# A change to a kernel

A Trainium2 kernel in raw Bass. Each change is traced through the code before it is run; then its result is given, and at the end why.

## The inputs

From the reference program:

~~~python
kernel_name = 'mk_perceiver_d1_seqx_r2_f409d2'
~~~

The reference program's inputs, by name, type and shape:

~~~text
x: float32 [32, 32, 1024]
ctx_2048: float32 [32, 257, 1024]
mask_BxS2_bk0: bool [32, 257]
L0_attn_Wq: float32 [1024, 1024]
L0_attn_Wk: float32 [1024, 1024]
L0_attn_Wv: float32 [1024, 1024]
L0_attn_Wo: float32 [1024, 1024]
L0_ffn_w_gate: float32 [4096, 1024]
L0_ffn_w_up: float32 [4096, 1024]
L0_ffn_w_down: float32 [1024, 4096]
~~~

## The kernel

This version passes the check below. Parts that the changes do not touch are left out, as marked.

~~~python
from contextlib import ExitStack
import concourse.bass as bass
from concourse import mybir
ALU = mybir.AluOpType
ACT = mybir.ActivationFunctionType
AX = mybir.AxisListType
F32 = mybir.dt.float32
F32R = mybir.dt.float32r
U8 = mybir.dt.uint8
P = 128
B, S, D, M = 32, 32, 1024, 257
MB = M // P * P
MT = MB // P
NT = B * S // P
BT = P // S
KD = D // P
HALF = 512
UNIT = 2048
H, DK = 16, 64
HG = 4
NG = H // HG
FT = HG * DK // P
DH = 4096
NC = DH // 256
SLOTS = 4
BIG = 1e30
CAUSAL_FILL = -3e38
EPS = 1e-5
RING = 3
KP = KD // 2
SC, PT, RO = 4, 5, 6
ATT_PAIRS = 4 * NG
ATT_USES = ATT_PAIRS // SLOTS
FFN_SLOTS = 3
BLK = 512
# ... lines 36 to 42 stand in the diff
    stack = ExitStack()
    with stack:
        offsets = {}
        def sb(where, name, shape, dt=F32):
            offsets[name] = nc.sbuf_base
            return where.enter_context(nc.sbuf_tensor(name, shape, dt))
        def sb_at(name, over, at, shape, dt=F32):
            return nc.alloc_sbuf_tensor_at(name, shape, dt, offset=offsets[over] + at)
        def sem(name):
            return stack.enter_context(nc.semaphore(name))
        x = sb(stack, "x", [P, NT, D])
        xn = [sb(stack, f"xn{i}", [P, D]) for i in range(2)]
        ident = sb(stack, "ident", [P, P])
        causal = sb(stack, "causal", [P, S])
        stats = sb(stack, "stats", [P, 2, 6])
        stats_next = sb(stack, "stats_next", [P, 2, 6])
        mean_var = sb(stack, "mean_var", [P, NT, 2])
        rstd = sb(stack, "rstd", [P, NT, 1])
        mean_var_next = sb(stack, "mean_var_next", [P, 2])
        var_next = sb(stack, "var_next", [P, 1])
        rstd_next = sb(stack, "rstd_next", [P, 1])
        shift = sb(stack, "shift", [P, NT, 1])
        minus_half = sb(stack, "minus_half", [P, NT])
        raw = [sb(stack, "raw0", [P, UNIT])]
        w_hi = [sb(stack, "w_hi0", [P, UNIT], F32R)]
        w_lo = [sb(stack, "w_lo0", [P, UNIT], F32R)]
        a = ExitStack()
        ctx0 = sb(a, "ctx0", [P, BT, 2, MT, HALF])
        ctx2 = sb(a, "ctx2", [P, BT, 2, MT, HALF])
        cT = [sb(a, f"cT{i}", [P, BT, 2, MB + 2]) for i in range(RING)]
        ctx1 = sb(a, "ctx1", [P, BT, 2, MT, HALF])
        ctx = [ctx0, ctx1, ctx2]
        xt = sb(a, "xt", [P, KD, P])
        pT = sb(a, "pT", [P, MT, P])
        ext_row = [sb(a, f"ext_row{i}", [P, D]) for i in range(2)]
        extT = sb(a, "extT", [P, KD, B])
        mask = sb(a, "mask", [P, NT, M], U8)
# ... lines 80 to 89 left out
        xT_hi = [None, sb(stack, "xT_hi1", [P, KD, HALF], F32R)]
        xT_lo = [None, sb(stack, "xT_lo1", [P, KD, HALF], F32R)]
        xT_hi[0] = sb(stack, "xT_hi0", [P, KD, HALF], F32R)
        xT_lo[0] = sb(stack, "xT_lo0", [P, KD, HALF], F32R)
# ... lines 94 to 115 left out
        K4 = 4 * HALF
# ... lines 117 to 134 left out
        ps = stack.enter_context(nc.psum_tensor("ps", [P, 8, HALF], F32))
# ... lines 136 to 182 left out
        k_kept = sem("k_kept")
        v_kept = sem("v_kept")
        att_done = sem("att_done")
        att_read = sem("att_read")
        att_top_ready = sem("att_top_ready")
        att_exp = sem("att_exp")
        att_turned = sem("att_turned")
        z_zero = sem("z_zero")
        pv_done = sem("pv_done")
        oT_hi_done = sem("oT_hi_done")
        oT_ready = sem("oT_ready")
        wo_done = sem("wo_done")
        wo_free = sem("wo_free")
        gate_split = sem("gate_split")
        gu_done = sem("gu_done")
        silu_done = sem("silu_done")
        h_done = sem("h_done")
        h_hi_done = sem("h_hi_done")
        h_ready = sem("h_ready")
        down_done = sem("down_done")
        down_added = sem("down_added")
        t_raw = sem("t_raw")
        t_hi_done = sem("t_hi_done")
        t_own = sem("t_own")
        t_ready = sem("t_ready")
        blk_full = [sem(f"blk_full{i}") for i in range(RAW_SLOTS)]
        sum_done = sem("sum_done")
        block_hi = sem("block_hi")
        block_lo = sem("block_lo")
        product_done = sem("product_done")
        part_kept = sem("part_kept")
        up_added = sem("up_added")
        c_done = sem("c_done")
        gate_silu = sem("gate_silu")
        hid_summed = sem("hid_summed")
        hid_diff = sem("hid_diff")
        hid_hi = sem("hid_hi")
# ... lines 220 to 225 stand in the diff
            return xn[1][:, half * HALF:(half + 1) * HALF]
        block = stack.enter_context(nc.Block())
        def by_act(c):
            return 2 if c % KP == 2 else 3
        def by_pe(c):
            return (c // KP, c % KP) not in LOADED
        def turned_before(c):
            return sum(by_pe(i) for i in range(c))
        def act_before(c):
            return sum(by_act(i) for i in range(c) if by_pe(i))
        def dve_before(c):
            return turned_before(c) * BT - act_before(c)
        ROW_BANKS = (6, 6, 0, 2, 6, 2, 6, 2)
        LAST_READOUT = 0
        def next_bank(t):
            return RO if t < NT - 1 else 2
        def row_buffer(t):
            return xn[0 if t and t % 2 == 0 else 1]
        TURN_BANKS = (2, 2, 2, 2, 2, 2, 2, 6)
        TURN_AFTER = (None, 0, 1, 2, 3, 4, 5, None)
        Q_BANKS = (0, 1, 4, 5)
        K_BANKS = (2, 3, 6, 7)
        HEADS = slice(0, FT * P)
        WITH_SCORES = (None, None, 0, 1, 3, 4, 5, 6)
        UNIT_BANKS = (0, 2, 0, 1, 0, 3, 2)
        UNIT_STARTS = (True, True, False, True, False, True, False)
        PARTS = ((0, 0), (1, 1), (1, 0), (0, 1))
        Y = 4
        X = 0
        DOWN_BANKS = (X, Y, X, Y, X, Y, X)
        DOWN_STARTS = (True, True, False, True, False, False, False)
        ADD_TO = ((0, 0), (0, 0), (0, 1), (1, 1), (1, 1), (0, 1), (1, 0))
        ADDED_TWICE = {1: 0, 4: 3, 5: 2}
        def part_of_x(place, q):
# ... lines 260 to 266 stand in the diff
            return (15 + 2 * k) % BLOCK_SLOTS
        def raw_of(unit, i):
            return (4 * unit + i) % RAW_SLOTS
        def raw_count(c, unit, i):
            return ((c - 1) * 2 + (1 + (4 * unit + i) // RAW_SLOTS)) * 16
        def hidden(tensor, part):
            i, j = part
            return tensor[:, i, j * HALF:(j + 1) * HALF]
        FIRST_HIDDEN = (0, 2, 1, 3)
        def token_tile(halves, t):
            return halves[t // 4][:, :, t % 4 * P:(t % 4 + 1) * P]
        @block.sync
        def _(sync):
            def context(t, h, b):
                return sync.dma_start(ctx[t % RING][:, b, h, :, :], ctx_in[(t * 2 + h) * BT + b])
            def tile(t):
                sync.dma_start(x[:, t, :], x_in[:, t, :]).then_inc(x_full[t % 4], 16)
                for h in range(2):
                    for b in range(BT):
                        context(t, h, b).then_inc(ctx_full[t % RING][h], 16)
            def loaded(t):
                for j in range(KP):
                    if (t, j) in LOADED:
                        c = t * KP + j
                        sync.wait_ge(scores_done, c - RING + 1)
                        n = LOADED.index((t, j))
                        sync.dma_start(cT[c % RING][:, :, :, :], turned_in[n]).then_inc(turned_full[n], 16)
            def extra_rows(t):
                sync.dma_start(ext_row[t % 2][:, :], ext_in[t]).then_inc(ext_full[t % 2], 16)
            for b in range(BT):
                context(0, 0, b).then_inc(first_full[0][b], 16)
                if b == 0:
                    sync.dma_start(x[:, 0, :], x_in[:, 0, :]).then_inc(x_full[0], 16)
            for b in range(BT):
                context(0, 1, b).then_inc(first_full[1][b], 16)
            tile(1)
            extra_rows(0)
# ... lines 304 to 337 left out
            def second_blocks(c):
                sync.wait_ge(sum_done, (c - 1) * 12 + 3)
                blocks(c, 6, 7)
                sync.wait_ge(block_lo, (c - 1) * WB + 5)
                blocks(c, 7, 8)
                sync.wait_ge(block_lo, (c - 1) * WB + 6)
                blocks(c, 8, 9)
                sync.wait_ge(sum_done, (c - 1) * 12 + 4)
                blocks(c, 9, 10)
                sync.wait_ge(sum_done, (c - 1) * 12 + 7)
                blocks(c, 10, 11)
                sync.wait_ge(block_lo, (c - 1) * WB + 12)
                blocks(c, 11, 12)
            sync.wait_ge(wo_done, NG * NT * 2)
            blocks(1, 0, 3)
            sync.wait_ge(h_ready, 4)
            blocks(1, 3, 4)
            sync.wait_ge(down_done, FIRST_ADDS)
            blocks(1, 4, 6)
            second_blocks(1)
            with sync.Fori(2, NC) as c:
                sync.wait_ge(block_lo, (c - 2) * WB + 13)
                blocks(c, 0, 1)
                sync.wait_ge(sum_done, (c - 2) * 12 + 8)
                blocks(c, 1, 2)
                sync.wait_ge(sum_done, (c - 2) * 12 + 9)
                blocks(c, 2, 3)
                sync.wait_ge(block_lo, (c - 2) * WB + 19)
                blocks(c, 3, 4)
                sync.wait_ge(block_lo, (c - 2) * WB + 20)
                blocks(c, 4, 5)
                sync.wait_ge(sum_done, (c - 2) * 12 + 12)
                blocks(c, 5, 6)
                second_blocks(c)
            for place in (1, 4, 5, 6):
                half, col = ADD_TO[place]
# ... lines 374 to 380 stand in the diff
        def _(pool):
            pool.memset(ident[:, :], 0.0).then_inc(const_done, 1)
            pool.memset(causal[:, :], 0.0).then_inc(const_done, 1)
            pool.memset(minus_half[:, :], -0.5).then_inc(const_done, 1)
            pool.wait_ge(const_done, 3)
            pool.affine_select(out=ident[:, :], in_=ident[:, :], compare_op=ALU.not_equal, fill=1.0,
                               base=0, pattern=[[-1, P]], channel_multiplier=1).then_inc(const_done, 1)
            for b in range(BT):
                q = slice(b * S, (b + 1) * S)
                pool.wait_ge(const_done, 4 + b)
                pool.affine_select(out=causal[q, :], in_=causal[q, :], compare_op=ALU.is_ge,
                                   fill=CAUSAL_FILL, base=0, pattern=[[-1, S]],
                                   channel_multiplier=1).then_inc(const_done, 1)
            def next_scale(t):
                pool.wait_ge(next_var_ready, t + 1)
                pool.tensor_tensor(rstd_next[:, :], var_next[:, :], minus_half[:, 0:1], ALU.pow)\
                    .then_inc(next_scale_ready, 1)
            def scales(n, t):
                count = (n - 1) * NT + t + 1
                pool.wait_ge(var_ready, count)
                pool.tensor_tensor(rstd[:, t, :], mean_var[:, t, 1:2], minus_half[:, 0:1], ALU.pow)\
                    .then_inc(pow_done, 1)
                pool.wait_ge(pow_done, count)
                pool.tensor_tensor(shift[:, t, :], mean_var[:, t, 0:1], rstd[:, t, :], ALU.mult)\
                    .then_inc(mean_scaled, 1)
                pool.wait_ge(mean_scaled, count)
                pool.tensor_scalar(shift[:, t, :], shift[:, t, :], -1.0, 1.0, ALU.mult, ALU.mult)\
                    .then_inc(scale_ready, 1)
            def weights(slot, pair, wslot):
                pool.wait_ge(hi_done, pair + 1)
                pool.tensor_tensor(w_lo[wslot][:, :], raw[slot][:, :], w_hi[wslot][:, :].bitcast(F32),
                                   ALU.subtract).then_inc(split_done[slot], 1)
            def ext_columns(t, j):
                c = t * KP + j
                if not by_pe(c):
                    return
# ... lines 417 to 422 left out
            def first_queries(parts):
                pool.wait_ge(hi_done, 1)
                for part in parts:
                    cols = slice(part * HALF, (part + 1) * HALF)
                    ins = pool.tensor_tensor(w_lo[0][:, cols], raw[0][:, cols],
                                             w_hi[0][:, cols].bitcast(F32), ALU.subtract)
                    if part == 3:
                        ins.then_inc(split_done[0], 1)
            def add_extra(t):
                pool.wait_ge(ext_weighted, t + 1)
                for half in range(2):
                    cols = slice(half * HALF, (half + 1) * HALF)
                    ins = pool.tensor_tensor(x[:, t, cols], x[:, t, cols], ext_row[t % 2][:, cols], ALU.add)
# ... lines 436 to 442 left out
            for t in range(NT):
# ... lines 444 to 455 left out
                elif t + 1 < NT:
# ... lines 457 to 472 left out
            def first_gate(parts):
                for part in parts:
                    cols = slice(part * HALF, (part + 1) * HALF)
                    ins = pool.tensor_tensor(w_lo[0][:, cols], raw[0][:, cols],
                                             w_hi[0][:, cols].bitcast(F32), ALU.subtract)
                    if part < 3:
# ... lines 479 to 503 left out
            def unit(c, u):
# ... lines 505 to 509 left out
                combine(s_sum, a21, a22, ALU.add)
# ... lines 511 to 550 left out
            A11, A12, A21, A22 = [hidden(hid, part) for part in ((0, 0), (1, 0), (0, 1), (1, 1))]
            pool.wait_ge(h_ready, 4)
            with pool.Fori(1, NC) as c:
# ... lines 554 to 558 left out
        def _(act):
# ... lines 560 to 583 left out
            def row_normalise(t):
# ... lines 585 to 587 left out
                elif t == 2:
                    act.wait_ge(next_psum, NT)
                elif t > 2:
# ... lines 591 to 657 left out
            def keep_queries(g, j):
                act.wait_ge(q_done, g * 4 + (j + 1))
                act.activation(qT[:, j % 2, (j // 2) * HALF:(j // 2 + 1) * HALF],
# ... lines 661 to 706 left out
                    act.wait_ge(wo_done, (g + 1) * (NT * 2))
                    pair_split(g, 5)
            keep_queries(0, 0)
            keep_queries(0, 1)
            with act.Fori(0, NG - 1) as g:
                group(g)
            group(NG - 1, last=True)
            turned_hi(2, NT - 3)
            normalise(2, NT - 2)
            act.wait_ge(wo_done, NG * NT * 2)
            pair_split(NG - 1, 5)
            weights(2, ATT_USES, 2)
            turned_hi(2, NT - 2)
            normalise(2, NT - 1)
            turned_hi(2, NT - 1)
            def first_hidden(n):
                k, half = n // 2, n % 2
                count = FIRST_HIDDEN.index(n) + 1
                act.wait_ge(gu_done, count)
                act.activation(sg(half), ps[:, 2 * n, :], ACT.Silu).then_inc(silu_done, 1)
                act.wait_ge(h_done, count)
                act.activation(h_hi[:, k, half * HALF:(half + 1) * HALF], gf(half), ACT.Copy)\
                    .then_inc(h_hi_done, 1)
            def turned_sum_hi(n, dst, src):
                act.wait_ge(t_raw, n)
                act.activation(dst, src, ACT.Copy).then_inc(t_hi_done, 1)
            def block_high(c, n):
                u, place = n // 7, n % 7
                whole = {0: 0, 1: 3, 5: 2} if u == 2 else {0: 0, 3: 3, 5: 2}
                if place in whole:
                    src = blk[raw_of(u, whole[place])]
                    act.wait_ge(blk_full[raw_of(u, whole[place])], raw_count(c, u, whole[place]))
                else:
                    src = blk[raw_of(u, 1)] if place == 4 else t_sum if u == 2 and place != 3 else s_sum
                    done = {3: 1, 2: 2, 4: 3, 6: 4}[place] if u == 2 else {1: 1, 2: 2, 4: 3, 6: 4}[place]
                    act.wait_ge(sum_done, (c - 1) * 12 + (4 * u + done))
                act.activation(b_hi[w_slot(n)][:, :], src[:, :], ACT.Copy).then_inc(block_hi, 1)
# ... lines 744 to 750 stand in the diff
                if k in (2, 3):
                    act.wait_ge(hid_summed, (c - 1) * 2 + {2: 2, 3: 1}[k])
                elif k in (4, 5):
                    act.wait_ge(hid_diff, (c - 1) * 2 + (k - 3))
                else:
                    act.wait_ge(c_done, (c - 1) * 8 + {0: 5, 1: 7, 6: 6}[k])
                act.activation(b_hi[h_slot(k)][:, :], src, ACT.Copy).then_inc(hid_hi, 1)
            def keep(c, u, i):
                act.wait_ge(product_done, (c - 1) * PRODUCTS + (7 * u + 2 * i + 1))
                if u == 1:
                    act.wait_ge(c_done, (c - 1) * 8 + (1, 4, 3)[i])
                act.activation(kept[i][:, :], ps[:, Y, :], ACT.Copy).then_inc(part_kept, 1)
            def gate_part(c, i):
                act.wait_ge(c_done, (c - 1) * 8 + (i + 1))
                here = hidden(hid, PARTS[i])
                act.activation(here, here, ACT.Silu).then_inc(gate_silu, 1)
            def chunk(c, last=False):
                keep(c, 0, 0)
                block_high(c, 6)
                after_product(c, 0)
                block_high(c, 7)
                keep(c, 0, 1)
                after_product(c, 2)
                block_high(c, 8)
                gate_part(c, 0)
                keep(c, 0, 2)
                after_product(c, 4)
                block_high(c, 9)
                block_high(c, 10)
                block_high(c, 11)
                gate_part(c, 1)
                gate_part(c, 2)
                after_product(c, 6)
                block_high(c, 12)
                gate_part(c, 3)
                block_high(c, 13)
# ... lines 787 to 830 left out
            act.wait_ge(down_done, FIRST_ADDS)
            block_high(1, 4)
            block_high(1, 5)
            with act.Fori(1, NC - 1) as c:
                chunk(c)
            chunk(NC - 1, last=True)
        @block.tensor
        def _(pe):
# ... lines 839 to 842 left out
            def turn(src, banks):
                for k in range(KD):
                    mm = pe.transpose(ps[:, banks + k // 4, (k % 4) * P:(k % 4 + 1) * P],
                                      src[:, k * P:(k + 1) * P], ident[:, :])
                return mm
            def next_turn(t):
# ... lines 849 to 852 left out
                elif t > 1:
                    pe.wait_ge(readout_free, t - 1)
                turn(xn[0], next_bank(t)).then_inc(next_psum, 1)
            def context(t, j):
# ... lines 857 to 862 left out
                for b in range(BT):
# ... lines 864 to 874 left out
                    for e in range(2):
                        at = (2 * j + e) % 4 * P
                        for m in range(MT):
                            mm = pe.transpose(ps[:, b, e * MB + m * P:e * MB + (m + 1) * P],
                                              ctx[t % RING][:, b, j // 2, m, at:at + P], ident[:, :])
                    mm.then_inc(c_psum, 1)
            def scores_of(t, j):
# ... lines 882 to 893 left out
                for e in range(2):
                    k = 2 * j + e
                    for b in range(BT):
                        q = slice(b * S, (b + 1) * S)
                        mm = pe.matmul(ps[q, SC, 0:M], xt[:, k, q], cT[c % RING][:, b, e, 0:M],
                                       start=(k == 0), stop=(k == KD - 1))
                mm.then_inc(scores_done, 1)
            def probabilities(t):
                pe.wait_ge(exp_done, t + 1)
                for m in range(MT):
                    mm = pe.transpose(ps[:, PT, m * P:(m + 1) * P], prob[:, m * P:(m + 1) * P], ident[:, :])
                mm.then_inc(pt_psum, 1)
            def readout(t):
# ... lines 907 to 916 left out
                for h in range(2):
                    for m in range(MT):
                        for b in range(BT):
                            q = slice(b * S, (b + 1) * S)
                            mm = pe.matmul(ps[q, bank + h, :], pT[:, m, q], ctx[t % RING][:, b, h, m, :],
                                           start=(m == 0), stop=(m == MT - 1), skip_group_check=True)
                mm.then_inc(readout_done, 1)
            def turn_rows(t):
# ... lines 925 to 927 left out
                elif t < 4:
# ... lines 929 to 979 left out
            def tokens(k, at, n):
                half, at = at // HALF, at % HALF
                return xT_hi[half][:, k, at:at + n], xT_lo[half][:, k, at:at + n]
            def scores(g, st):
                for h in range(HG):
                    r = slice((h % 2) * DK, (h % 2 + 1) * DK)
                    mm = pe.matmul(ps[:, h % 2, (h // 2) * P:(h // 2 + 1) * P],
                                   qT[r, h // 2, st * P:(st + 1) * P],
                                   kT[r, h // 2, st * P:(st + 1) * P], start=True, stop=True)
                mm.then_inc(att_done, 1)
            def job(bank, pair, j, slices=range(KD), at=0, n=HALF):
                for k in slices:
                    mm = three(ps[:, bank, at:at + n], stationary(pair % 2, j % 2, k),
                               tokens(k, (j // 2) * HALF + at, n), start=(k == 0), stop=(k == KD - 1))
                return mm
            def group(g, last=False):
# ... lines 996 to 1003 left out
                def values(t):
                    W = HG * DK
# ... lines 1006 to 1009 left out
                    for k in range(KD):
                        mm = three(ps[:, 5, 0:W], tokens(k, t * P, P),
                                   (w_hi[0][:, k * W:(k + 1) * W], w_lo[0][:, k * W:(k + 1) * W]),
                                   start=(k == 0), stop=(k == KD - 1))
                    mm.then_inc(v_done, 1)
                def attend(t):
# ... lines 1016 to 1020 left out
                    for h in range(HG):
                        r = slice((h % 2) * DK, (h % 2 + 1) * DK)
                        mm = pe.matmul(ps[r, 4, (h // 2) * P:(h // 2 + 1) * P], v[:, t, h * DK:(h + 1) * DK],
                                       att_z[t % 2][:, (h % 2) * 2 + h // 2, :], start=True, stop=True)
                    mm.then_inc(pv_done, 1)
                def project(t):
# ... lines 1027 to 1029 left out
                    for half in range(2):
                        pe.wait_ge(wo_free, g * 16 + (2 * t + half + 1))
                        for f in range(FT):
                            at = f * D + half * HALF
                            mm = three(ps[:, 6 + half, :], (oT_hi[t % 2][:, f, :], oT_lo[t % 2][:, f, :]),
                                       (w_hi[1][:, at:at + HALF], w_lo[1][:, at:at + HALF]),
                                       start=(f == 0), stop=(f == FT - 1))
                        mm.then_inc(wo_done, 1)
# ... lines 1038 to 1089 left out
            def gate_up(c, k, half, first=False):
                n = 2 * k + half
                if not first:
                    pe.wait_ge(down_added, (c - 1) * 16 + (8 + 2 * n + 2))
                for u in range(2):
                    mm = job(2 * n + u, k, 2 * half + u)
                mm.then_inc(gu_done, 1)
            def down(c):
                pe.wait_ge(split_done[2], c + (ATT_USES + 1))
                for i in range(2 * NT):
# ... lines 1100 to 1106 left out
                    else:
                        pe.wait_ge(down_added, c * 16 + (i - 7))
                    for k in range(2):
                        at = k * D + half * HALF
                        mm = three(ps[:, i % 8, :],
                                   (h_hi[:, k, t * P:(t + 1) * P], h_lo[:, k, t * P:(t + 1) * P]),
                                   (w_hi[2][:, at:at + HALF], w_lo[2][:, at:at + HALF]),
                                   start=(k == 0), stop=(k == 1))
                    mm.then_inc(down_done, 1)
            pe.wait_ge(split_done[1], ATT_USES + 1)
            job(4, 1, 0)
            pe.wait_ge(wo_free, NG * NT * 2 + 2)
            norm_tile(2, NT - 1)
            job(5, 1, 1).then_inc(gu_done, 1)
            pe.wait_ge(xt_ready, 2 * NT)
            for k in range(2):
                gate_up(0, k, 1, first=True)
            down(0)
            TOKENS = ((xT_hi[0], xT_lo[0], 0), (xT_hi[1], xT_lo[1], 0), (w_hi[0], w_lo[0], None),
                      (xT_hi[0], xT_lo[0], 4), (t3_hi, t3_lo, None), (w_hi[1], w_lo[1], None),
                      (xT_hi[1], xT_lo[1], 4))
            TURNED = (0, 2, 3, 0, 1, 4, 0)
            def token_side(place, s):
                hi, lo, first = TOKENS[place]
                if first is None:
                    return hi[:, s * HALF:(s + 1) * HALF], lo[:, s * HALF:(s + 1) * HALF]
                return hi[:, first + s, :], lo[:, first + s, :]
            def unit(c, u):
                for place in range(7):
                    n = 7 * u + place
                    slot, bank = w_slot(n), Y + UNIT_BANKS[place]
                    pe.wait_ge(block_lo, (c - 1) * WB + (n + 1))
                    if TURNED[place]:
                        pe.wait_ge(t_ready, TURNED[place])
                    if place == 0 and u == 0:
                        pe.wait_ge(down_added, added(c - 1, 5, 0))
                    if place == 0 and u == 1:
                        pe.wait_ge(part_kept, (c - 1) * 6 + 3)
# ... lines 1145 to 1151 stand in the diff
                        pe.wait_ge(part_kept, (c - 1) * 6 + (3 * u + place // 2))
                    if place == 6:
                        if u == 0:
                            pe.wait_ge(c_done, (c - 1) * 8 + 2)
                        else:
                            pe.wait_ge(up_added, (c - 1) * 4 + 2)
                    for s in range(4):
                        stat = (b_hi[slot][:, s * P:(s + 1) * P], b_lo[slot][:, s * P:(s + 1) * P])
                        moving = token_side(place, s)
                        first = UNIT_STARTS[place] and s == 0
                        for m, (a, b) in enumerate(((0, 0), (0, 1), (1, 0))):
                            mm = pe.matmul(ps[:, bank, :], stat[a], moving[b], start=first and m == 0,
                                           stop=(s == 3 and m == 2), skip_group_check=True)
                    mm.then_inc(product_done, 1)
            def down_unit(c):
                for place in range(7):
                    w, h = w_slot(14 + place), h_slot(place)
                    pe.wait_ge(block_lo, (c - 1) * WB + (15 + place))
                    if place < 4:
                        pe.wait_ge(hid_lo, (c - 1) * 4 + (place + 1))
                    else:
                        pe.wait_ge(hid_lo_late, (c - 1) * 3 + (place - 3))
                    if place == 1:
                        pe.wait_ge(c_done, c * 8)
                    for i in range(4):
                        if i % 2 == 0 and place != 1:
                            pe.wait_ge(down_added, added(c, place - 2, i // 2) if place else added(c - 1, 6, i // 2))
                        stat = [part[:, i * P:(i + 1) * P] for part in (b_hi[h], b_lo[h])]
                        moving = b_hi[w][:, :], b_lo[w][:, :]
                        for m, (a, b) in enumerate(((0, 0), (0, 1), (1, 0))):
                            mm = pe.matmul(ps[:, DOWN_BANKS[place] + i, :], stat[a], moving[b],
                                           start=DOWN_STARTS[place] and m == 0, stop=m == 2,
# ... lines 1184 to 1189 stand in the diff
                down_unit(c)
        @block.vector
        def _(dve):
            marks = [0]
            def noted(ins):
                marks[0] += 1
                ins.then_inc(dve_first, 1)
            def noted_wait():
                dve.wait_ge(dve_first, marks[0])
            def both_stats(dst, t):
                for half in range(2):
                    ins = dve.bn_stats(dst[:, half, :], x[:, t, half * HALF:(half + 1) * HALF])
                return ins
            def next_stats(t):
                dve.wait_ge(x_full[t % 4], (t // 4 + 1) * 16)
                noted(both_stats(stats_next, t))
                noted_wait()
                noted(dve.bn_aggr(mean_var_next[:, :], stats_next[:, :, :]))
                noted_wait()
                dve.tensor_scalar(var_next[:, :], mean_var_next[:, 1:2], EPS, None, ALU.add)\
                    .then_inc(next_var_ready, 1)
            def next_normalise(t):
                dve.wait_ge(next_scale_ready, t + 1)
                if t:
                    dve.wait_ge(next_psum, t)
                dve.tensor_scalar(xn[0][:, :], x[:, t, :], mean_var_next[:, 0:1], rstd_next[:, :],
                                  ALU.subtract, ALU.mult).then_inc(next_ready, 1)
            def next_turned(t):
                dve.wait_ge(next_psum, t + 1)
                dve.tensor_copy(flat(xt[:, 4:8, :]), ps[:, next_bank(t) + 1, :]).then_inc(next_dve_done, 1)
            def context(t, j):
                c = t * KP + j
                if not by_pe(c):
                    return
                for b in range(by_act(c), BT):
                    dve.wait_ge(c_psum, turned_before(c) * BT + b + 1)
                    dve.tensor_copy(cT[c % RING][:, b, :, 0:MB], ps[:, b, :].rearrange("p (e m) -> p e m", e=2))\
                        .then_inc(c_dve_done, 1)
            def fills(t):
# ... lines 1229 to 1231 left out
                noted(dve.tensor_scalar(fill[:, :], mask[:, t, :], BIG, -BIG, ALU.mult, ALU.add))
            def softmax(t):
# ... lines 1234 to 1239 left out
                noted(dve.tensor_tensor(sc_sb[:, :], sc_sb[:, :], fill[:, :], ALU.add))
# ... lines 1241 to 1251 left out
            def add_readout(t):
# ... lines 1253 to 1256 left out
                for half in range(2):
                    part = x[:, t, half * HALF:(half + 1) * HALF]
                    ins = dve.scalar_tensor_tensor(out=part, in0=ps[:, bank + half, :],
                                                   scalar=inv_valid[:, 0:1], in1=part, op0=ALU.mult,
                                                   op1=ALU.add)
                ins.then_inc(readout_free, 1)
            def row_stats(t):
# ... lines 1264 to 1268 left out
                dve.tensor_scalar(mean_var[:, t, 1:2], mean_var[:, t, 1:2], EPS, None, ALU.add)\
# ... lines 1270 to 1323 left out
            def tile_stats(t):
# ... lines 1325 to 1328 left out
                dve.tensor_scalar(mean_var[:, t, 1:2], mean_var[:, t, 1:2], EPS, None, ALU.add)\
# ... lines 1330 to 1335 left out
            def add_projected(g, t):
                for half in range(2):
                    dve.wait_ge(wo_done, g * 16 + (2 * t + half + 1))
                    part = x[:, t, half * HALF:(half + 1) * HALF]
                    dve.tensor_tensor(part, ps[:, 6 + half, :], part, ALU.add).then_inc(wo_free, 1)
            def group(g, last=False):
                for j in range(2 * FT):
                    dve.wait_ge(k_done, g * 4 + (j + 1))
                    dve.tensor_copy(kT[:, j % 2, (j // 2) * HALF:(j // 2 + 1) * HALF], ps[:, K_BANKS[j], :])\
                        .then_inc(k_kept, 1)
                def mask_scores(st):
                    two = st % 2
                    dve.wait_ge(att_done, g * 8 + (st + 1))
                    for b in range(BT):
                        q = slice(b * S, (b + 1) * S)
                        src = ps[q, 0:2, 0:2 * P].rearrange("p e (h k) -> p e h k", h=2)
                        ins = dve.tensor_tensor(
                            att[two][q, :, :, :], src[:, :, :, b * S:(b + 1) * S],
                            causal[q, :].unsqueeze(1).unsqueeze(1).broadcast_to([S, 2, 2, S]), ALU.add)
# ... lines 1355 to 1416 left out
                        heads_lo(NT - 1)
                    if st >= 2:
                        if st != NT - 1:
                            add_projected(g, st - 2)
                        if st == NT + 1:
                            dve.wait_ge(hi_done, ATT_PAIRS + 2)
                            dve.tensor_tensor(w_lo[1][:, :], raw[1][:, :], w_hi[1][:, :].bitcast(F32),
                                              ALU.subtract).then_inc(split_done[1], 1)
                        dve.wait_ge(wo_free, g * 16 + 2 * st)
                        tile_stats(st - 2)
            dve.wait_ge(z_zero, 2)
            dve.wait_ge(const_done, 4 + BT)
            start = own[0]
            base = at.base
            with dve.Fori(0, NG - 1) as g:
                at.base = g * GROUP_MARKS + base
                group(g)
                assert own[0] - start == GROUP_MARKS, own[0] - start
            at.base = base + GROUP_MARKS * (NG - 2)
            group(NG - 1, True)
            turned_lo(2, NT - 2)
            turned_lo(2, NT - 1)
            def first_hidden(n):
                k, half = n // 2, n % 2
                cols = slice(half * HALF, (half + 1) * HALF)
                dve.wait_ge(silu_done, FIRST_HIDDEN.index(n) + 1)
                if n >= 2:
                    dve.wait_ge(h_ready, FIRST_HIDDEN.index(n - 2) + 1)
                dve.tensor_tensor(gf(half), sg(half), ps[:, 2 * n + 1, :], ALU.mult).then_inc(h_done, 1)
            def first_hidden_lo(n):
                k, half = n // 2, n % 2
                cols = slice(half * HALF, (half + 1) * HALF)
                dve.wait_ge(h_hi_done, FIRST_HIDDEN.index(n) + 1)
                dve.tensor_tensor(h_lo[:, k, cols], gf(half), h_hi[:, k, cols].bitcast(F32),
                                  ALU.subtract).then_inc(h_ready, 1)
            def first_add(first, last):
                for i in range(first, last):
# ... lines 1454 to 1460 stand in the diff
                        flat(xT_lo[half][:, inputs[j], :]).bitcast(F32))
            b11, b21 = b_side(0, 0), b_side(0, 1)
            b12, b22 = b_side(1, 0), b_side(1, 1)
            step = [0]
            def combine(dst, one, other, op, raw=False):
                ins = dve.tensor_tensor(dst, one, other, op)
                if raw:
                    ins.then_inc(t_raw, 1)
                else:
                    ins.then_inc(t_own, 1)
                    step[0] += 1
            def combined():
                dve.wait_ge(t_own, step[0])
            def turned_sum_lo(n, dst, src, high):
                dve.wait_ge(t_hi_done, n)
                dve.tensor_tensor(dst, src, high.bitcast(F32), ALU.subtract).then_inc(t_ready, 1)
            first_hidden(0)
            dve.wait_ge(split_done[0], ATT_USES + 1)
            combine(raw[0][:, :], b22[0], b12[0], ALU.subtract)
            first_hidden_lo(0)
            first_hidden(2)
            combine(raw[1][:, :], b22[1], b12[1], ALU.subtract)
            first_hidden_lo(2)
            combined()
            combine(raw[1][:, :], raw[1][:, :], raw[0][:, :], ALU.add, raw=True)
            dve.wait_ge(split_done[3], ATT_USES)
            combine(t1_raw[:, :], b12[0], b11[0], ALU.subtract)
            dve.wait_ge(gu_done, 3)
            dve.wait_ge(t_raw, 1)
            combine(t2_raw[:, :], raw[1][:, :], b11[0], ALU.add)
            first_hidden(1)
            turned_sum_lo(1, t3_lo[:, :], raw[1][:, :], t3_hi[:, :])
            first_hidden_lo(1)
            combined()
            combine(t1_raw[:, :], t1_raw[:, :], b12[1], ALU.add)
            combined()
            combine(t1_raw[:, :], t1_raw[:, :], b11[1], ALU.subtract, raw=True)
            combine(t2_raw[:, :], t2_raw[:, :], b11[1], ALU.add, raw=True)
            first_hidden(3)
            dve.wait_ge(t_raw, 3)
            combine(t4_raw[:, :], b21[0], t2_raw[:, :], ALU.subtract)
            first_hidden_lo(3)
            turned_sum_lo(2, flat(xT_lo[1][:, 0:4, :]), t1_raw[:, :], flat(xT_hi[1][:, 0:4, :]))
            first_add(0, 5)
            turned_sum_lo(3, w_lo[0][:, :], t2_raw[:, :], w_hi[0][:, :])
            first_add(5, 10)
            combined()
            combine(t4_raw[:, :], t4_raw[:, :], b21[1], ALU.add, raw=True)
            first_add(10, 16)
            turned_sum_lo(4, w_lo[1][:, :], t4_raw[:, :], w_hi[1][:, :])
            SUM_OF = ((1, 0, 1), (2, 2, 0), (3, 2, 3), (2, 1, 2))
            def gather(c, u, i):
                bank, k, to = SUM_OF[i]
                if i == 1:
                    dve.wait_ge(part_kept, (c - 1) * 6 + (3 * u + 3))
                else:
                    dve.wait_ge(product_done, (c - 1) * PRODUCTS + (7 * u + i + 4))
                if u == 0:
                    dve.tensor_tensor(hidden(hid, PARTS[i]), ps[:, Y + bank, :], kept[k][:, :], ALU.add)\
                        .then_inc(c_done, 1)
                else:
                    dve.tensor_tensor(ps[:, Y + to, :], ps[:, Y + bank, :], kept[k][:, :], ALU.add)\
                        .then_inc(up_added, 1)
                    dve.wait_ge(up_added, (c - 1) * 4 + (i + 1))
                    dve.wait_ge(gate_silu, (c - 1) * 4 + (i + 1))
                    here = hidden(hid, PARTS[i])
                    dve.tensor_tensor(here, ps[:, Y + to, :], here, ALU.mult).then_inc(c_done, 1)
            def combine_hidden(dst, one, other, op):
                dve.tensor_tensor(dst, one, other, op).then_inc(hid_summed, 1)
            def low(c, k):
                src = (A11, A12, h_sum[1][:, :], h_sum[0][:, :])[k]
                dve.wait_ge(hid_hi, (c - 1) * HB + (k + 1))
# ... lines 1533 to 1539 stand in the diff
                bank = DOWN_BANKS[place] + 2 * q
                part = part_of_x(place, q)
                dve.tensor_tensor(part, ps[:, bank:bank + 2, :], part, ALU.add).then_inc(down_added, 1)
            A11, A12, A21, A22 = [hidden(hid, part) for part in ((0, 0), (1, 0), (0, 1), (1, 1))]
            with dve.Fori(1, NC) as c:
                for i in range(4):
                    gather(c, 0, i)
                gather(c, 1, 0)
                gather(c, 1, 1)
                low(c, 0)
                gather(c, 1, 2)
                low(c, 1)
                gather(c, 1, 3)
                dve.wait_ge(c_done, c * 8)
                combine_hidden(h_sum[0][:, :], A21, A22, ALU.add)
                dve.wait_ge(hid_summed, (c - 1) * 2 + 1)
                combine_hidden(h_sum[1][:, :], h_sum[0][:, :], A11, ALU.subtract)
                add(c, 0, 0)
                low(c, 2)
                add(c, 0, 1)
                low(c, 3)
                add(c, 1, 0)
                add(c, 1, 1)
                for place in range(2, 7):
                    for q in range(2):
                        add(c, place, q)
GROUP_MARKS = 16
def flat(ap):
    n = len(ap.shape)
    names = "abcd"[:n - 1]
    return ap if n == 2 else ap.rearrange(f"p {' '.join(names)} -> p ({' '.join(names)})")
def flat3(t):
    return t[:, :, :, :].rearrange("p a b c -> p (a b c)")
def tile_psum(ps, bank):
    return ps[:, bank:bank + 2, :].rearrange("p e (k n) -> p (e k) n", n=P)
def kernel(x, ctx_2048, mask_BxS2_bk0, L0_attn_Wq, L0_attn_Wk, L0_attn_Wv, L0_attn_Wo,
           L0_ffn_w_gate, L0_ffn_w_up, L0_ffn_w_down):
# ... lines 1577 to 1580 left out
    halves = ctx[:, :MB].reshape(NT, BT, MT, P, 2, HALF).transpose(0, 4, 1, 3, 2, 5)\
        .reshape(NT * 2 * BT, P, MT, HALF)
    def turned(t, j):
        part = ctx[t * BT:(t + 1) * BT, :, j * 2 * P:(j + 1) * 2 * P].reshape(BT, M, 2, P).transpose(3, 0, 2, 1)
        return np.pad(part, ((0, 0), (0, 0), (0, 0), (0, MB + 2 - M)))
    def tiles_of(w, first, n):
        part = np.asarray(w)[first * P:(first + n) * P]
        return part.reshape(n, P, KD, P).transpose(3, 0, 2, 1).reshape(P, -1)
    def moving(w, first, n):
        part = np.asarray(w)[first * P:(first + n) * P]
        return part.reshape(n * P, KD, P).transpose(2, 1, 0).reshape(P, -1)
    def by_input(w, first, n):
        part = np.asarray(w)[:, first * P:(first + n) * P]
        return part.reshape(D, n, P).transpose(2, 1, 0).reshape(P, -1)
# ... lines 1595 to 1601 left out
    def a_blocks(w, c):
        part = np.asarray(w)[2 * c * P:(2 * c + 2) * P].reshape(2, P, 2, 4, P).transpose(0, 2, 4, 3, 1)
        return [part[i, j].reshape(P, BLK) for i, j in ((0, 0), (1, 0), (1, 1), (0, 1))]
    def d_blocks(w, c):
        part = np.asarray(w)[:, 2 * c * P:(2 * c + 2) * P].reshape(2, HALF, 2, P).transpose(2, 0, 3, 1)
        return [part[i, j] for i, j in ((0, 0), (0, 1), (1, 1), (1, 0))]
    blocks = []
    for c in range(1, NC):
# ... lines 1610 to 1628 left out
~~~

## The check

Each version is built for the chip and then run in the instruction-level simulator with its race detector on. The run must end, and the outputs must be finite and agree with the reference within bounds. A version can fail by a data race, a semaphore race, a deadlock, NaN or inf, wrong values, a read of memory that it has not written, or a refusal by the build. The simulator fills memory that was never written with NaN and refuses most reads of bytes that still belong to an earlier tile. The race detector takes semaphore waits and drains, with what follows from them, as order. Queue order serves between TensorE's matmuls and transposes, except in the row-tile case below; on another engine it does not order a compute instruction's write after an earlier compute instruction's read, whatever the distance. It also counts as data races, when nothing orders them, two engines on one PSUM bank and 32-partition quadrant, reads included; two matmuls from different row tiles of one tiling mode into one bank and quadrant; and two Pool instructions in which different Q7 cores both read or both write the same 16 partitions, the cores being counted from each operand's start partition. A wait on an engine's compute instruction covers its earlier compute instructions. Most reads of SBUF or PSUM bytes last written under another tensor's name are refused, padding included.

## Change 1, to the kernel above

~~~diff
--- before.py
+++ after.py
@@ -36,7 +36,8 @@
 RAW_BLOCKS, RAW_SLOTS = 12, 6
 WB, HB, BLOCK_SLOTS = 21, 7, 7
 PRODUCTS = 14
-FIRST_ADDS, ADDS = 2 * NT, 14
+FIRST_ADDS, ADDS, PAIRS = 2 * NT, 15, 14
+FIRST_ADDED = FIRST_ADDS + 1
 WARM = 12
 LOADED = ((5, 0), (6, 0), (7, 0))
 def build(nc, x_in, ctx_in, w_in, block_in, mask_in, ext_in, ext_t_in, turned_in, out):
@@ -220,6 +221,7 @@
         hid_lo = sem("hid_lo")
         hid_lo_late = sem("hid_lo_late")
         pair_done = sem("pair_done")
+        third_done = sem("third_done")
         def sg(half):
             return xn[0][:, half * HALF:(half + 1) * HALF]
         def gf(half):
@@ -260,7 +262,7 @@
             half, col = ADD_TO[place]
             return x[:, half * 4 + 2 * q:half * 4 + 2 * q + 2, col * HALF:(col + 1) * HALF]
         def added(c, place, q):
-            return c * ADDS + (FIRST_ADDS - ADDS + 2 * place + q + 1)
+            return c * ADDS + (FIRST_ADDED - ADDS + 2 * place + q + 1 + (place == 6 and q == 1))
         def w_slot(n):
             return (n if n < 14 else 14 + 2 * (n - 14)) % BLOCK_SLOTS
         def h_slot(k):
@@ -374,7 +376,7 @@
                 cols = slice(col * HALF, (col + 1) * HALF)
                 for i in range(4):
                     t = half * 4 + i
-                    sync.wait_ge(down_added, added(NC - 1, place, i // 2))
+                    sync.wait_ge(down_added, added(NC - 1, place, i // 2) - (place == 6 and i == 2))
                     sync.dma_start(out[t * P:(t + 1) * P, cols], x[:, t, cols]).then_inc(stored, 16)
             sync.wait_ge(stored, 16 * 2 * NT)
         @block.gpsimd
@@ -744,7 +746,7 @@
             def after_product(c, n):
                 act.wait_ge(product_done, (c - 1) * PRODUCTS + (n + 1))
             def after_down(c, place):
-                act.wait_ge(pair_done, (c - 1) * ADDS + 2 * (place + 1))
+                act.wait_ge(pair_done, (c - 1) * PAIRS + 2 * (place + 1))
             def hidden_high(c, k):
                 src = (hidden(hid, (0, 0)), hidden(hid, (1, 0)), h_sum[1][:, :], h_sum[0][:, :],
                        hidden(hid, (0, 1)), h_sum[0][:, :], hidden(hid, (1, 1)))[k]
@@ -1145,7 +1147,7 @@
                     if place == 1:
                         if u == 0:
                             pe.wait_ge(down_added, added(c - 1, 5, 1))
-                            pe.wait_ge(down_added, FIRST_ADDS)
+                            pe.wait_ge(down_added, FIRST_ADDED)
                         else:
                             pe.wait_ge(c_done, (c - 1) * 8 + 4)
                     if place in (2, 4):
@@ -1184,6 +1186,8 @@
                                            skip_group_check=True)
                         if i % 2:
                             mm.then_inc(pair_done, 1)
+                        elif place == 6 and i == 2:
+                            mm.then_inc(third_done, 1)
             with pe.Fori(1, NC) as c:
                 unit(c, 0)
                 unit(c, 1)
@@ -1454,7 +1458,8 @@
                     t, half = i // 2, i % 2
                     part = x[:, t, half * HALF:(half + 1) * HALF]
                     dve.wait_ge(down_done, i + 1)
-                    dve.tensor_tensor(part, ps[:, i % 8, :], part, ALU.add).then_inc(down_added, 1)
+                    dve.tensor_tensor(part, ps[:, i % 8, :], part, ALU.add)\
+                        .then_inc(down_added, 2 if i == 2 * NT - 1 else 1)
             inputs = (slice(0, 4), slice(4, 8))
             def b_side(half, j):
                 return (flat(xT_hi[half][:, inputs[j], :]).bitcast(F32),
@@ -1533,7 +1538,18 @@
                 dve.tensor_tensor(b_lo[h_slot(k)][:, :], src, b_hi[h_slot(k)][:, :].bitcast(F32),
                                   ALU.subtract).then_inc(hid_lo, 1)
             def add(c, place, q):
-                dve.wait_ge(pair_done, (c - 1) * ADDS + (2 * place + q + 1))
+                if place == 6 and q == 1:
+                    half, col = ADD_TO[place]
+                    for i in (2, 3):
+                        if i == 2:
+                            dve.wait_ge(third_done, c)
+                        else:
+                            dve.wait_ge(pair_done, c * PAIRS)
+                        part = x[:, half * 4 + i, col * HALF:(col + 1) * HALF]
+                        dve.tensor_tensor(part, ps[:, DOWN_BANKS[place] + i, :], part, ALU.add)\
+                            .then_inc(down_added, 1)
+                    return
+                dve.wait_ge(pair_done, (c - 1) * PAIRS + (2 * place + q + 1))
                 dve.wait_ge(down_added, added(c - 1, 6, 1))
                 if place in ADDED_TWICE:
                     dve.wait_ge(down_added, added(c, ADDED_TWICE[place], q))
~~~

### Trace

1. The hunks in order.
- Constants: `ADDS` goes from 14 to 15, `PAIRS` = 14 is new, and `FIRST_ADDED` = 16 + 1 = 17.
- New semaphore `third_done`.
- `added()` uses `FIRST_ADDED` and one extra for place 6, q 1.
- Sync: the store wait is lowered by one at place 6, i 2.
- ScalarE: `after_down` multiplies by `PAIRS`.
- TensorE: `unit`, place 1, waits for `FIRST_ADDED`. `down_unit`, place 6, i 2, increments `third_done`.
- VectorE: `first_add` increments by 2 at i = 15. `add(c, 6, 1)` becomes two 512-column adds on banks 2 and 3, into `x[:, 6, 0:512]` and `x[:, 7, 0:512]`.

2. `down_added` counts. `first_add` runs i = 0..15. After i = 14 the value is 15, and after i = 15 it is 17. `added(c, place, q)` is 15c + 3 + 2·place + q, plus 1 for (6, 1).
- Chunk 1: place 0 q 0 brings 18, and `added(1,0,0)` = 18. Place 6 q 0 is the thirteenth add, giving 30, and the formula gives 30. The two singles give 31 and 32, and `added(1,6,1)` = 15 + 3 + 13 + 1 = 32.
- Chunk 8: the start is 17 + 7·15 = 122. Place 3 q 1 is the eighth add, giving 130, and the formula gives 120 + 3 + 7 = 130.
- Chunk 15: the start is 17 + 14·15 = 227. Place 6 q 0 gives 240, then 241 and 242, and `added(15,6,1)` = 225 + 17 = 242.

The formula matches the increments throughout.

3. Do the waits that reach back into the prologue still mean the right adds? `added(0,5,0)` = 13 is met by i = 12 (bank 4), which TensorE needs before unit place 0 writes bank 4. `added(0,5,1)` = 14 is followed by `pe.wait_ge(down_added, FIRST_ADDED)` = 17, met only by i = 15. That covers i = 14 on bank 6, the bank of place 1, and i = 15 on bank 7. `added(0,6,0)` = 15 and `added(0,6,1)` = 17 come later in `down_unit(1)`, when 17 has already been seen. With the old limit of 16, the same 17 would have been the first value to meet it. `down(0)` waits for i − 7, at most 8, below the step of 2. The printed waits `wait_ge(down_done, FIRST_ADDS)` concern `down_done`, which still rises by one per add job to 16, so leaving `FIRST_ADDS` there is right.

4. Is `.then_inc(down_added, 2 if i == 2 * NT - 1 else 1)` legal on a VectorE instruction? The Trainium skill (top page, Key Constraints) says compute semaphores increment by 1, and every other compute increment in the printed code is 1. It describes no build check or failure for a larger step. This point does not close from a printed line and remains a risk. By value it is harmless: all increments of `down_added` in the printed lines are VectorE's, in one queue, and no printed wait asks for 16.

5. `pair_done` and `third_done`. In `down_unit`, each place increments `pair_done` at i = 1 and 3, so 14 per chunk. The new branch is an `elif` of `if i % 2`, so the pair increments are undisturbed. For place 6, `pair_done` reaches 14(c−1) + 13 at i = 1 and 14c at i = 3. The waits are `(c - 1) * PAIRS + (2 * place + q + 1)` = 14(c−1) + 13 for q 0, and `c * PAIRS` for i = 3. ScalarE's `after_down(c, 6)` asks for 14c too. Without its hunk it would have asked for 15(c−1) + 14, which is out of step from chunk 2; it has been converted. `third_done` rises once per chunk, to 1, 8, 15 in chunks 1, 8, 15, against `wait_ge(third_done, c)`. One engine increments it, so a wait has a single meeting increment.

6. Could VectorE and TensorE meet in a PSUM bank? At place 6 `DOWN_BANKS` is 0, so i = 2 writes bank 2 and i = 3 writes bank 3. The first single add reads `ps[:, 2, :]` once `third_done` has reached c. That increment sits on the last of the i = 2 matmuls, and the matmuls before it complete in program order according to the TensorE page. TensorE may then be writing bank 3 during this add, a different bank. The second single reads bank 3 after 14c, after all of i = 3. TensorE's following work is `unit(c + 1, 0)` on banks 4 to 7.

7. When is bank 2 or 3 written again? `down_unit(c + 1)`, place 0, at i = 2 waits for `added(c, 6, 1)`, for c = 1 the value 32, the second single add. It covers bank 2's reader (31) as well. At i = 0 it waits for 30, the reader of banks 0 and 1. Within the chunk, place 6 at i = 2 waits for `added(c, 4, 1)`, the previous reader of banks 2 and 3. `start` remains False at place 6 and accumulation onto place 4 is untouched.

8. The early `return` skips `dve.wait_ge(down_added, added(c - 1, 6, 1))`. The VectorE page says that queue adjacency does not make a same-engine read after write safe, so is an ordering lost? `x[:, 6, 0:512]` and `x[:, 7, 0:512]` belong to `ADD_TO[6]` = (1, 0), which no other place uses. Their previous writers are place 6 of chunk c − 1, or `first_add` i = 12 and 14 for c = 1. VectorE has already executed `add(c, 0, 0)`, which waits for exactly `added(c - 1, 6, 1)`: 17 for c = 1, 32 for c = 2. That wait covers both singles. The two new adds touch different tiles of `x` and need no wait between them. `ADDED_TWICE` lacks place 6, so nothing else was skipped. Places 1, 4 and 5 still wait for their partner through `added`.

9. Final stores. Place 6 has `ADD_TO` (1, 0), so t = 4..7. i = 0, 1 wait for 240. i = 2 waits for 242 − 1 = 241 and sends t = 6, written by the single at 241. i = 3 waits for 242 and sends t = 7. The reads of `x[:, 6, ...]` by the DMA overlap only the write of `x[:, 7, ...]`. Place 5 i = 3 waits for 225 + 3 + 11 = 239, the last add of place 5.

10. Operands and progress. Each single takes `ps[:, 2 or 3, :]`, [128, 512] fp32, and a [128, 512] SBUF part, with one PSUM input and an SBUF output. This is legal and finishes shapes equal. No new bytes are read uninitialised. For a cycle: VectorE's wait on `third_done` needs TensorE place 6 i = 2, which needs `added(c, 4, 1)`, issued earlier by VectorE. ScalarE's `after_down` waits are on TensorE counts. No cycle appears. Left-out lines of sync, Pool and ScalarE could hold a wait on these semaphores, but none is printed and nothing is concluded from them.

11. Weighing. All printed counts agree at first, middle and last chunk, and no wait was lost without an earlier equivalent. The riskiest new access is the read of bank 2 while TensorE works on bank 3, closed by `dve.wait_ge(third_done, c)` with the increment on the i = 2 matmul. The remaining doubt is the increment by 2 on a compute instruction. The forecast is that the version passes.

Verdict before the run: it passes the check (chance of passing: 86 in 100).

### Result

The version passed the check. It also gave the right result on a Trainium2 chip.

## Why change 1 passed

A near version failed with a data race:

~~~text
PsumBankConflict: PSUM bank conflict (core 0): PE WRITE(ps) and the earlier DVE READ(ps) both use PSUM bank 4, partitions 0-31, and nothing orders them: the earlier instruction is DVE instruction #745 and engine PE is only synchronized with DVE instructions through #744.
Prior Instruction I-6134 : DVE TensorTensor wait:S[down_done]>=13 out=[dt.float32@x_set+6144:[[8192, 128], [1, 512]]] in=[dt.float32@ps_set+2048:[[4096, 128], [1, 512]], dt.float32@x_set+6144:[[8192, 128], [1, 512]]] op=AluOpType.add  update:S[down_added]++1
[cut]
~~~

From that version to this one:

~~~diff
--- before.py
+++ after.py
@@ -38,4 +38,5 @@
 PRODUCTS = 14
 FIRST_ADDS, ADDS, PAIRS = 2 * NT, 15, 14
+FIRST_ADDED = FIRST_ADDS + 1
 WARM = 12
 LOADED = ((5, 0), (6, 0), (7, 0))
@@ -262,5 +263,5 @@
             return x[:, half * 4 + 2 * q:half * 4 + 2 * q + 2, col * HALF:(col + 1) * HALF]
         def added(c, place, q):
-            return c * ADDS + (FIRST_ADDS - ADDS + 2 * place + q + 1 + (place == 6 and q == 1))
+            return c * ADDS + (FIRST_ADDED - ADDS + 2 * place + q + 1 + (place == 6 and q == 1))
         def w_slot(n):
             return (n if n < 14 else 14 + 2 * (n - 14)) % BLOCK_SLOTS
@@ -1147,5 +1148,5 @@
                         if u == 0:
                             pe.wait_ge(down_added, added(c - 1, 5, 1))
-                            pe.wait_ge(down_added, FIRST_ADDS)
+                            pe.wait_ge(down_added, FIRST_ADDED)
                         else:
                             pe.wait_ge(c_done, (c - 1) * 8 + 4)
@@ -1458,5 +1459,6 @@
                     part = x[:, t, half * HALF:(half + 1) * HALF]
                     dve.wait_ge(down_done, i + 1)
-                    dve.tensor_tensor(part, ps[:, i % 8, :], part, ALU.add).then_inc(down_added, 1)
+                    dve.tensor_tensor(part, ps[:, i % 8, :], part, ALU.add)\
+                        .then_inc(down_added, 2 if i == 2 * NT - 1 else 1)
             inputs = (slice(0, 4), slice(4, 8))
             def b_side(half, j):
~~~

The change most easily breaks where the chunk formula reaches back into the prologue. `added(c - 1, 5, 0)` for c = 1 must name the `first_add` that reads bank 4 last, i = 12, which brings `down_added` to 13. With `ADDS` = 15, `FIRST_ADDED - ADDS + 2 * place + q + 1` gives 17 - 15 + 10 + 1 = 13. The near version had `FIRST_ADDS - ADDS`, giving 12, so TensorE's first write of bank 4 was ordered only behind i = 11. The message shows exactly that: the unordered DVE read has `down_done` >= 13, which is i = 12 (bank 12 % 8 = 4), and PE is synchronised only through the DVE instruction before it.

Raising the base by one needs a matching count: `.then_inc(down_added, 2 if i == 2 * NT - 1 else 1)` lifts the prologue's total to 17, so each chunk's formula meets its own adds (18 for the first of chunk 1, 32 for its last). The old kernel had 14 adds per chunk and 16 - 14 + 11 = 13, also right.

The rule that decides it comes from the message and the PSUM page: two engines on one bank and quadrant need an order. The counts come from the code.

The trace in hindsight. Step 3 decided it: it recounted `added(0,5,0)` = 13 against i = 12 on bank 4, the very wait that was one short in the near version. Step 2's counts (17, 32, 242) hold, as do steps 7 and 8 on bank reuse and the skipped wait. Step 4's doubt, a compute increment of 2, is settled by this result: the build and simulator accept it here, and the chip gave the right result. Step 10 left open waits in left-out lines; the pass shows none broke the check. Step 11 named the read of bank 2 as riskiest, whereas the near version broke at the prologue wait that step 3 had closed.

To carry over. When the number of increments per iteration of a shared semaphore changes, recompute the waits of the first iteration that reach back into the prologue, and match each to the particular instruction that last used the bank.
